# A change to a kernel

A Trainium2 kernel in raw Bass. Each change is traced through the code before it is run; then its result is given, and at the end why.

## The inputs

From the reference program:

~~~python
kernel_name = 'mk_decoder_preln_d4_seqx_r8_54ed21'
~~~

The reference program's inputs, by name, type and shape:

~~~text
x: float32 [4, 256, 256]
ctx_2048: float32 [4, 256, 256]
L0_attn_Wq: float32 [256, 512]
L0_attn_Wk: float32 [256, 256]
L0_attn_Wv: float32 [256, 256]
L0_attn_Wo: float32 [512, 256]
L0_ffn_up_kernel: float32 [256, 1024]
L0_ffn_up_bias: float32 [1024]
L0_ffn_down_kernel: float32 [1024, 256]
L0_ffn_down_bias: float32 [256]
L1_attn_ln1_g: float32 [256]
L1_attn_ln1_b: float32 [256]
L1_attn_ln2_g: float32 [256]
L1_attn_ln2_b: float32 [256]
L1_attn_tm_w: float32 [256]
L1_attn_tm_u: float32 [256]
L1_attn_tm_mu_r: float32 [256]
L1_attn_tm_mu_k: float32 [256]
L1_attn_tm_mu_v: float32 [256]
L1_attn_tm_Wr: float32 [256, 256]
L1_attn_tm_Wk: float32 [256, 256]
L1_attn_tm_Wv: float32 [256, 256]
L1_attn_tm_Wout: float32 [256, 256]
L1_attn_cm_mu_r: float32 [256]
L1_attn_cm_mu_k: float32 [256]
L1_attn_cm_Wr: float32 [256, 256]
L1_attn_cm_Wk: float32 [256, 256]
L1_attn_cm_Wv: float32 [256, 256]
L1_xattn_gamma: float32 []
L1_ffn_down_w: float32 [256, 128]
L1_ffn_down_b: float32 [128]
L1_ffn_up_w: float32 [128, 256]
L1_ffn_up_b: float32 [256]
L1_ffn_router_w: float32 [256, 8]
L1_ffn_router_b: float32 [8]
L1_ffn_shared_w1: float32 [128, 128]
L1_ffn_shared_b1: float32 [128]
L1_ffn_shared_w2: float32 [128, 128]
L1_ffn_shared_b2: float32 [128]
L1_ffn_core_w: float32 [256, 256]
L1_ffn_core_b: float32 [256]
L1_ffn_e0_w1: float32 [128, 128]
L1_ffn_e0_b1: float32 [128]
L1_ffn_e0_w2: float32 [128, 128]
L1_ffn_e0_b2: float32 [128]
L1_ffn_e1_w1: float32 [128, 256]
L1_ffn_e1_b1: float32 [256]
L1_ffn_e1_w2: float32 [256, 128]
L1_ffn_e1_b2: float32 [128]
L1_ffn_e2_w1: float32 [128, 384]
L1_ffn_e2_b1: float32 [384]
L1_ffn_e2_w2: float32 [384, 128]
L1_ffn_e2_b2: float32 [128]
L1_ffn_e3_w1: float32 [128, 512]
L1_ffn_e3_b1: float32 [512]
L1_ffn_e3_w2: float32 [512, 128]
L1_ffn_e3_b2: float32 [128]
L1_ffn_e4_w1: float32 [128, 128]
L1_ffn_e4_b1: float32 [128]
L1_ffn_e4_w2: float32 [128, 128]
L1_ffn_e4_b2: float32 [128]
L1_ffn_e5_w1: float32 [128, 256]
L1_ffn_e5_b1: float32 [256]
L1_ffn_e5_w2: float32 [256, 128]
L1_ffn_e5_b2: float32 [128]
L1_ffn_e6_w1: float32 [128, 384]
L1_ffn_e6_b1: float32 [384]
L1_ffn_e6_w2: float32 [384, 128]
L1_ffn_e6_b2: float32 [128]
L1_ffn_e7_w1: float32 [128, 512]
L1_ffn_e7_b1: float32 [512]
L1_ffn_e7_w2: float32 [512, 128]
L1_ffn_e7_b2: float32 [128]
L2_attn_wq: float32 [256, 256]
L2_attn_wk: float32 [256, 64]
L2_attn_wv: float32 [256, 64]
L2_attn_wo: float32 [256, 256]
L2_ffn_router_w: float32 [16, 256]
L2_ffn_w_gate: float32 [16, 256, 176]
L2_ffn_w_up: float32 [16, 256, 176]
L2_ffn_w_down: float32 [16, 176, 256]
L2_ffn_sh_gate: float32 [256, 704]
L2_ffn_sh_up: float32 [256, 704]
L2_ffn_sh_down: float32 [704, 256]
L2_ffn_sh_gate_w: float32 [256, 1]
L3_attn_wq: float32 [256, 256]
L3_attn_wk: float32 [256, 64]
L3_attn_wv: float32 [256, 64]
L3_attn_wo: float32 [256, 256]
L3_xattn_w: float32 [256]
L3_xattn_u: float32 [256]
L3_ffn_W_up: float32 [1024, 256]
L3_ffn_W_gate: float32 [1024, 256]
L3_ffn_W_down: float32 [256, 1024]
~~~

## The kernel

This version passes the check below. Parts that the changes do not touch are left out, as marked.

~~~python
from contextlib import ExitStack
import numpy as np
import concourse.bass as bass
from concourse import mybir
F32 = mybir.dt.float32
BF16 = mybir.dt.bfloat16
U32 = mybir.dt.uint32
ALU = mybir.AluOpType
ACT = mybir.ActivationFunctionType
AX = mybir.AxisListType.X
P = 128
B, T, D = 4, 256, 256
TT = B * T // P
KD = D // P
CH = 512
NCH = B * T // CH
TPC = CH // P
# ... lines 18 to 52 left out
A_AT, A_N = columns(A_SIZES)
B_AT, B_N = columns(B_SIZES)
L_AT, L_N = columns(L_SIZES)
# ... lines 56 to 84 left out
        first = d % 2 == 0 if paired else d < hd // 2
# ... lines 86 to 110 left out
def build_decoder(nc, x, ctx, wa, wb, wl, w2s, w2u, w2d, vec, rowv, const, out):
    es = ExitStack()
    def sb(name, shape, dt=F32):
        return es.enter_context(nc.sbuf_tensor(name, shape, dt))
    def sem(name):
        return es.enter_context(nc.semaphore(name))
    X = sb("X", [P, TT, D])
    H = sb("H", [P, TT, D])
# ... lines 119 to 121 left out
    WA = sb("WA", [P, A_N])
# ... lines 123 to 129 left out
    WB = wb_store.enter_context(nc.sbuf_tensor("WB", [P, B_N], F32))
    PS = es.enter_context(nc.psum_tensor("PS", [P, 8, 512], F32))
# ... lines 132 to 139 left out
    wB = lambda name, k=None: part(WB, B_AT, name, k)
    wL = lambda name, k=None: part(WA, L_AT, name, k)
# ... lines 142 to 165 left out
    S = {n: sem(n) for n in names}
    done = dict.fromkeys(names, 0)
# ... lines 168 to 175 left out
    for name, (before, ended) in OVER.items():
        S[name] = S[before]
        done[name] = ended
# ... lines 179 to 182 left out
    def loads(sp):
# ... lines 184 to 186 left out
        last = A_AT["wr"][0]
        first = A_AT["o0"][0]
# ... lines 189 to 206 left out
    def warm(pe, bank, n):
        for _ in range(n):
            pe.matmul(PS[:, bank, :].rearrange("p (a n) -> p a n", a=4), identb[:],
                      identb[:].rearrange("p (a n) -> p a n", a=1).to_broadcast([P, 4, P]), start=True, stop=True)
    def norm_steps(st, src, dst, dstT=None, first=False, rows=None, pre=None, copies=None, parts=None, tbank=None, begun=True):
# ... lines 212 to 220 left out
        tbank = tbank or (lambda g: g)
        two = lambda g: slice(2 * g, 2 * g + 2)
        turned = lambda g: PS[:, tbank(g), :].rearrange("p (k n) -> p k n", k=KD)
        left = lambda g: dstT(slice(0, KD), g)
        split = lambda j, g: parts[:, j, :, g * 256:(g + 1) * 256]
        def begin():
# ... lines 227 to 234 left out
        def columns(eng, g):
# ... lines 236 to 239 left out
        def tokens(eng, g):
            eng.wait_ge(S["normed"], d["normed"] + 2 * g + 2)
        def measure(dve, g):
# ... lines 243 to 253 left out
        def apply(dve, g):
# ... lines 255 to 260 left out
        def rest_of(dve, g):
            dve.wait_ge(S["part_first"], d["part_first"] + g + 1)
            dve.tensor_tensor(left(g), turned(g), split(0, g), ALU.subtract).then_inc(S["part_rest"], 1)
        def third(dve, g):
# ... lines 265 to 276 left out
        def vector_rest(dve):
# ... lines 278 to 304 left out
        def root(act, g):
# ... lines 306 to 309 left out
        def copy(act, g):
# ... lines 311 to 313 left out
            else:
                act.activation(split(0, g), turned(g), ACT.Copy).then_inc(S["part_first"], 1)
        def second(act, g):
            act.wait_ge(S["part_rest"], d["part_rest"] + g + 1)
            act.activation(split(1, g), left(g), ACT.Copy).then_inc(S["part_second"], 1)
# ... lines 319 to 328 left out
        def product(pe, g):
            lhs, rhs, nk = rows
            for t in (2 * g, 2 * g + 1):
                for k in range(nk):
                    last = pe.matmul(PS[:, 4 + g, t % 2 * D:(t % 2 + 1) * D], lhs(k, t), rhs(k), start=k == 0, stop=k == nk - 1)
                last.then_inc(S["o_proj"], 1)
        def turn(pe, g):
            if first and g == 0:
                pe.wait_ge(S["ident_in"], 16)
            tokens(pe, g)
            for k in range(KD):
                for j in range(2):
                    last = pe.transpose(PS[:, tbank(g), k * 256 + j * P:k * 256 + (j + 1) * P],
                                        dst[:, 2 * g + j, k * P:(k + 1) * P], ident)
            last.then_inc(S["turned"], 1)
# ... lines 344 to 350 stand in the diff
            ps = PS[:, 4 + g, :].rearrange("p (t n) -> p t n", t=2)
            if gate is None:
                link(dve, dve.tensor_tensor(v, ps, v, ALU.add), "dve_chain")
# ... lines 354 to 359 left out
    BEGUN = 2
    def to_HT(k, g):
        return HT[:, k, g * 256:(g + 1) * 256]
    def capped_attention(QT, KT, V, wo, scale, softcap, after):
# ... lines 364 to 368 left out
        with ExitStack() as st:
            def tmp(name, shape, dt=F32):
                return st.enter_context(nc.sbuf_tensor(name + tag, shape, dt))
# ... lines 372 to 380 left out
            with nc.Block() as block:
                @block.tensor
                def _(pe):
                    def score(p):
# ... lines 385 to 387 left out
                        for n in range(2):
                            for h in range(2):
# ... lines 390 to 392 left out
                                last = pe.matmul(scores(p)[:, h, n * T:n * T + T - n * P], k, q, start=True, stop=True,
                                                 skip_group_check=True, tile_position=(at, 0))
                        last.then_inc(S["cap_scores"], 1)
                    def product(g):
# ... lines 397 to 404 left out
                        for what in range(2):
                            for n in range(2):
                                for s in range(4):
                                    at = 32 * s
                                    src = PT[:, (2 * g + s // 2) % 6, s % 2, n * T:n * T + T - n * P]
                                    if what == 0:
                                        lhs = V[:, 2 * b + n, (u // 2) * P + at:(u // 2) * P + at + 32]
                                        last = pe.matmul(values(g)[at:at + 32, n * P:T], lhs, src, start=n == 0, stop=n == 1,
                                                         skip_group_check=True, tile_position=(0, at))
                                    else:
                                        last = pe.matmul(sums(b)[at:at + 32, n * P:T], ones8[:, u, :], src,
                                                         start=u == 0 and n == 0, stop=u == UNITS - 1 and n == 1,
                                                         skip_group_check=True, tile_position=(0, at))
# ... lines 418 to 504 left out
    def shifted_attention(hd, causal, scale, queries, keys, values, output, gamma=None, norm=None, ready=None, prepare=None,
# ... lines 506 to 514 left out
        with ExitStack() as st:
            def tmp(name, shape, dt=F32):
                return st.enter_context(nc.sbuf_tensor(name + tag, shape, dt))
# ... lines 518 to 520 left out
            if r == 1:
                M4, R4, S4 = (tmp(x, [P, 2, 2, 4]) for x in ("MA", "MB", "MC"))
                MR = tmp("MR", [P, 2, T], BF16)
# ... lines 524 to 533 left out
            turned = PS[:, 2, 0:P].bitcast(BF16)
# ... lines 535 to 1037 left out
    def project_paired(w, hd, V, spread, arrived=None, begun=None, **norm_of):
# ... lines 1039 to 1136 left out
    def grouped_attention(layer, w, hd, scale, arrived=None, turned=False, copies=None, **norm_of):
        QT = HT
        st = ExitStack()
# ... lines 1140 to 1158 left out
    def self_attention(layer, w, nq, hd, scale, softcap, arrived, beside):
        st = ExitStack()
        QT = st.enter_context(nc.sbuf_tensor(f"QT{layer}", [P, nq, B * T], F32))
        KT = st.enter_context(nc.sbuf_tensor(f"KT{layer}", [P, 2, B * T], F32))
        V = st.enter_context(nc.sbuf_tensor(f"V{layer}", [P, TT, D], F32))
        project(w, nq, hd, QT, KT, V, beside, arrived, first=masks)
        norm = norm_steps(st, X, H)
# ... lines 1166 to 1238 left out
        turn = {m + 2: m for m in range(early)}
# ... lines 1240 to 1284 left out
        return dict(begin=begin, tensor=beside_tensor, vector=beside_vector, scalar=beside_scalar, turn=turned_over, copy=copied)
# ... lines 1286 to 1299 left out
                    def go_up(i, c):
                        if i == 0:
                            norm["columns"](pe, 2 * c + 1)
                        if i >= 1:
                            pe.wait_ge(S["act_out"], d["act_out"] + NCH * (i - 1) + c + 1)
                        for k in range(KD):
                            for j in range(3):
                                last = pe.matmul(PS[:, 2 * c + 1, :], up(i, k), parts[:, j, k, c * CH:(c + 1) * CH],
                                                 start=k == 0 and j == 0, stop=k == KD - 1 and j == 2)
                        last.then_inc(S["up_ps"], 1)
# ... lines 1310 to 1315 left out
                    def last_down(c):
                        for j, name in enumerate(("pr_first", "pr_second", "pr_third")):
                            pe.wait_ge(S[name], d[name] + NCH * (n - 1) + c + 1)
                            for q in range(TPC):
                                last = down_step(n - 1, c, q, j)
                        last.then_inc(S["down_ps"], 1)
                    def down_step(i, c, q, j):
                        t = c * TPC + q
                        return pe.matmul(PS[:, 4 + t // 2, (t % 2) * D:(t % 2 + 1) * D], AP_[:, j, c, q * P:(q + 1) * P],
                                         down(i), start=False, stop=i == n - 1 and j == 2, skip_group_check=True)
# ... lines 1326 to 1351 left out
                        dve.tensor_tensor(AP_[:, 2, m % NCH], a, AP_[:, 1, m % NCH], ALU.subtract).then_inc(S["pr_third"], 1)
# ... lines 1353 to 1389 left out
    def mixing():
# ... lines 1391 to 1393 left out
        with ExitStack() as st:
# ... lines 1395 to 1401 left out
            EK = tmp("EK", [P, KD, B * T])
# ... lines 1403 to 1414 left out
            with nc.Block() as block:
# ... lines 1416 to 1531 left out
                def _(pe):
# ... lines 1533 to 1539 left out
                    def product(g, n, w, bank):
# ... lines 1541 to 1639 left out
                def _(act):
                    def root(which, g, at):
# ... lines 1642 to 1673 left out
                    def gates(g):
# ... lines 1675 to 1686 left out
                    for g in range(B + 3):
                        if g < B:
                            keep(g)
                        if 1 <= g <= B:
                            root(1, g - 1, 2)
                        if 3 <= g <= B + 2:
                            pad_second(g - 3)
                        if g == 5:
                            squares(0)
                            gates(0)
                    for g in range(1, B):
                        squares(g)
                        gates(g)
                    for g in range(B):
# ... lines 1701 to 1707 stand in the diff
        owner = [e for e in range(E1) for _ in range(FB1[e])]
        work = [(f, c) for f in (NF, *range(NF)) for c in range(NCH)]
        NWK = len(work)
        CORE = (2, 3, 6, 7)
        with ExitStack() as st:
            def tmp(name, shape, dt=F32):
                return st.enter_context(nc.sbuf_tensor(name + tag, shape, dt))
            G, LG, PRB, RK = (tmp(x, [P, TT, E]) for x in ("G", "LG", "PRB", "RK"))
            r1, r2 = (tmp(x, [P, TT]) for x in ("ra", "rb"))
            GT, GH, MT = (tmp(x, [P, B * T]) for x in ("GT", "GH", "MT"))
            C1, C2 = (MT[:, j * TT * E * E:(j + 1) * TT * E * E].rearrange("p (t e f) -> p t e f", t=TT, e=E) for j in range(2))
            GB = tmp("GB", [P, E, B * T])
            cc = tmp("cc", [P, 4])
            bsum = tmp("bsum", [P, D])
# ... lines 1722 to 1727 stand in the diff
            with nc.Block() as block:
                @block.sync
                def _(sp):
                    sp.wait_ge(S["gates_copied"], d["gates_copied"] + 1)
                    sp.dma_start(gate_rows[0:E, :], GT[0:E, :]).then_inc(S["gates_sent"], 16)
                    sp.wait_ge(S["gates_sent"], d["gates_sent"] + 16)
# ... lines 1734 to 1737 left out
                def _(pe):
                    def go_up(n):
                        f, c = work[n]
                        if n < 2:
                            pe.wait_ge(S["narrow_gelu"], c + 1)
                        else:
                            pe.wait_ge(S["act_out"], d["act_out"] + n - 1)
                        w = wB("w1")[:, f * P:(f + 1) * P] if f < NF else wB("sh1")
                        pe.matmul(PS[:, n % 2, :], w, GH[:, c * CH:(c + 1) * CH], start=True, stop=True).then_inc(S["up_ps"], 1)
                    def go_down(n):
                        f, c = work[n]
                        pe.wait_ge(S["mult_out"], d["mult_out"] + n + 1)
                        w = wB("w2")[:, f * P:(f + 1) * P] if f < NF else wB("sh2")
                        pe.matmul(PS[:, 4 + c, :], w, HB[:, n % 4, :], start=n < NCH, stop=n >= NWK - NCH
                                  ).then_inc(S["down_ps"], 1)
# ... lines 1753 to 1775 left out
                    route(1).then_inc(S["route_logits"], 1)
# ... lines 1777 to 1779 left out
                    warm(pe, 5, 8)
                    pe.wait_ge(S["gates"], d["gates"] + 1)
                    for t in range(TT):
                        last = pe.transpose(PS[0:E, 4 + t // 4, (t % 4) * P:(t % 4 + 1) * P], G[:, t, :], ident)
                    last.then_inc(S["turned"], 1)
# ... lines 1785 to 1787 left out
                    for n in range(NWK):
                        if n + 2 < NWK:
                            go_up(n + 2)
# ... lines 1791 to 1802 stand in the diff
                        act.wait_ge(S["narrow"], c + 1)
                        act.activation(GH[:, c * CH:(c + 1) * CH], PS[:, 2 + c, :], ACT.Gelu, bias=vv("b_down1")
                                       ).then_inc(S["narrow_gelu"], 1)
                    narrow_gelu(0)
                    norm["copy"](act, 2)
                    norm["copy"](act, 3)
                    act.wait_ge(S["dve_mark"], d["dve_mark"] + 1)
                    act.activation(PRB[:], PRB[:], ACT.Exp).then_inc(S["act_mark"], 1)
                    act.wait_ge(S["dve_mark"], d["dve_mark"] + 2)
                    act.activation(LG[:], LG[:], ACT.Exp).then_inc(S["act_mark"], 1)
                    narrow_gelu(1)
                    act.activation(GX, HT[:], ACT.Gelu).then_inc(S["core_gelu"], 1)
                    for n, (f, c) in enumerate(work):
                        act.wait_ge(S["up_ps"], d["up_ps"] + n + 1)
                        if n >= 4:
# ... lines 1818 to 1823 stand in the diff
                    norm["tokens"](pool, TT // 2 - 1)
                    pool.wait_ge(S["row_sum"], 1)
                    pool.wait_ge(S["gates"], d["gates"] + 1)
                    row = bsum[:].rearrange("p (a n) -> p a n", a=1).to_broadcast([P, TT, D])
                    pool.tensor_tensor(X[:], X[:], row, ALU.add).then_inc(S["row_added"], 1)
                @block.vector
                def _(dve):
                    L = lambda ins: link(dve, ins, "dve_chain")
                    def add(g):
                        dve.wait_ge(S["o_proj"], d["o_proj"] + g + 1)
                        v = X[:, 2 * g:2 * g + 2, :]
                        ps = PS[:, CORE[g], :].rearrange("p (t n) -> p t n", t=2)
                        dve.tensor_tensor(v, ps, v, ALU.add).then_inc(S["x_added"], 1)
# ... lines 1837 to 1839 left out
                    dve.wait_ge(S["route_logits"], d["route_logits"] + 1)
# ... lines 1841 to 1843 left out
                    dve.tensor_tensor(PRB[:], LG[:], wide(r1), ALU.subtract).then_inc(S["dve_mark"], 1)
                    dve.wait_ge(S["act_mark"], d["act_mark"] + 1)
# ... lines 1846 to 1849 left out
                    dve.tensor_tensor(LG[:], PRB[:], wide(r2), ALU.subtract).then_inc(S["dve_mark"], 1)
# ... lines 1851 to 1859 left out
                    dve.wait_ge(S["act_mark"], d["act_mark"] + 2)
# ... lines 1861 to 1863 left out
                    dve.tensor_tensor(G[:], LG[:], wide(r2), ALU.mult).then_inc(S["gates"], 1)
                    dve.wait_ge(S["turned"], d["turned"] + 1)
                    dve.tensor_copy(GT[0:E, :].rearrange("p (a n) -> p a n", a=2), PS[0:E, 4:6, :]).then_inc(S["gates_copied"], 1)
# ... lines 1867 to 1871 left out
                    for n, (f, c) in enumerate(work):
# ... lines 1873 to 1876 left out
                        dve.wait_ge(S["act_out"], d["act_out"] + n + 1)
                        if n >= 4:
                            dve.wait_ge(S["down_ps"], d["down_ps"] + n - 3)
                        if f < NF:
                            ins = dve.scalar_tensor_tensor(HB[:, n % 4, :], HA[:, n % 4, :], gelu_b1[:, f:f + 1],
                                                           GB[:, owner[f], c * CH:(c + 1) * CH], ALU.subtract, ALU.mult)
# ... lines 1883 to 1898 stand in the diff
        PAIRS = TT * TOP2
        reused = {"placed": "cap_tanh", "weighed": "cap_exp", "built": "cap_masked", "located": "cap_pv", "coded": "cap_scores",
                  "hidden_turned": "cap_copied", "hidden_copied": "cap_wide"}
        for name, before in reused.items():
            S[name] = S[before]
            done[name] = done[before]
        with ExitStack() as st:
            def tmp(name, shape, dt=F32):
                return st.enter_context(nc.sbuf_tensor(name + tag, shape, dt))
# ... lines 1908 to 1912 left out
            AO, MO = (tmp(x, [P, NCH, CH]) for x in ("AO", "MO"))
# ... lines 1914 to 1956 left out
            with nc.Block() as block:
# ... lines 1958 to 1985 left out
                def _(pe):
                    def go_up(i, c, halves=(0, 1)):
                        if 0 in halves:
                            if c == 0:
                                pe.wait_ge(S[f"w_slot{i % RING2}"], 16 * (i // RING2 + 1))
                            if i == FRONT:
                                pe.wait_ge(S["mult_out"], d["mult_out"] + routed(NBLK - 1))
                            elif i >= 1:
                                pe.wait_ge(S["mult_out"], d["mult_out"] + units(i - 1, c))
                        last_half = 0 if i == NSH - 1 else 1
                        for half in halves:
                            if half > last_half:
                                continue
                            for k in range(KD):
                                last = pe.matmul(PS[:, 2 * c + half, :], chunk(i, half)[:, k * P:(k + 1) * P],
                                                 HT[:, k, c * CH:(c + 1) * CH], start=k == 0, stop=k == KD - 1)
                            if half == last_half:
                                last.then_inc(S["up_ps"], 1)
                    def go_down(i, c):
# ... lines 2005 to 2007 left out
                        for j in range(TPC):
                            t = c * TPC + j
                            last = pe.matmul(PS[:, 4 + t // 2, (t % 2) * D:(t % 2 + 1) * D], MO[:, c, j * P:(j + 1) * P],
                                             chunk(i, 2), start=i in (0, FRONT) and t % 2 == 0, stop=i in (FRONT - 1, NSH - 1),
                                             skip_group_check=True)
# ... lines 2013 to 2019 left out
                    def count(pe):
# ... lines 2021 to 2024 left out
                        for t in range(1, TT):
                            pe.matmul(PS[:, 7, t * E2:n], ones[:], m[:, 0:(TT - t) * E2], start=False, stop=t == TT - 1,
                                      skip_group_check=True)
                        for t in range(TT):
                            last = pe.matmul(PS[:, 7, n:n + E2], ones[:], m[:, t * E2:(t + 1) * E2], start=False, stop=t == TT - 1,
                                             skip_group_check=True)
# ... lines 2031 to 2129 left out
                def _(act):
# ... lines 2131 to 2138 left out
                    def turned(b):
# ... lines 2140 to 2186 left out
                def _(dve):
# ... lines 2188 to 2195 left out
                        dve.tensor_tensor(MO[0:n, c], ps, AO[0:n, c], ALU.mult).then_inc(S["mult_out"], 1)
# ... lines 2197 to 2202 left out
                        dve.tensor_tensor(HID[:, b % 2, 0:I2], up_bank(b)[:, I2:2 * I2], AE[:, b % 2], ALU.mult).then_inc(S["mult_out"], 1)
# ... lines 2204 to 2222 left out
                    dve.tensor_tensor(PRB, LB, wide(r1), ALU.subtract).then_inc(S["dve_mark"], 1)
# ... lines 2224 to 2245 left out
                    dve.tensor_copy(CNT[:], PS[:, 7, 0:(TT + 1) * E2]).then_inc(S["gates_copied"], 1)
# ... lines 2247 to 2322 left out
                    for g in range(BEGUN):
                        if g == 0:
                            dve.wait_ge(S["down_ps"], d["down_ps"] + units(NSH - 1, 0))
# ... lines 2326 to 2329 left out
                def _(pool):
                    def gather(b):
                        j = b % RINGX
                        if b >= RINGX:
                            pool.wait_ge(S["turned"], d["turned"] + b - RINGX + 1)
# ... lines 2335 to 2344 left out
                    for b in range(NBLK):
                        if b + RINGX + AHEAD < NBLK:
                            gather(b + RINGX + AHEAD)
# ... lines 2348 to 2354 stand in the diff
                return st.enter_context(nc.sbuf_tensor(name + tag, shape, dt))
            O, PN, QN = (tmp(x, [P, KD, B, T + 1]) for x in ("O", "PN", "QN"))
            KEEP, EK, EV, AO, EN, NV = (tmp(x, [P, KD, B, T]) for x in ("KEEP", "EK", "EV", "AO", "EN", "NV"))
# ... lines 2358 to 2363 stand in the diff
            old = lambda a, b: a[:, :, b, 0:T]
            pair = lambda bank: PS[:, bank, :].rearrange("p (k t) -> p k t", k=KD)
            dens, nums = (lambda b: pair(b % 2)), (lambda b: pair(2 + b % 2))
            with nc.Block() as block:
                @block.vector
                def _(dve):
                    def gaps(b):
                        norm["columns"](dve, b)
# ... lines 2372 to 2388 left out
                    def olds(b):
                        dve.wait_ge(S["old_exp"], b + 1)
                        dve.wait_ge(S["totals"], 2 * KD * b + KD)
                        dve.tensor_tensor(EK[:, :, b, :], AO[:, :, b, :], old(QN, b), ALU.mult).then_inc(S["old_sums"], 1)
                        if b == 0:
                            dve.wait_ge(S["totals"], 2 * KD * (b + 1))
                            dve.tensor_tensor(KEEP[:, :, b, :], AO[:, :, b, :], old(PN, b), ALU.mult).then_inc(S["old_values"], 1)
# ... lines 2396 to 2411 left out
                    norm["apply"](dve, 2)
                    gaps(1)
                    norm["apply"](dve, 3)
                    for b in range(B):
# ... lines 2416 to 2418 left out
                            gaps(2)
                        else:
                            quotients(b - 1)
# ... lines 2422 to 2427 stand in the diff
                        pool.wait_ge(S["new_exp"], b + 1)
                        if b:
                            pool.wait_ge(S["old_sums"], b + 1)
                            pool.wait_ge(S["totals"], 2 * KD * (b + 1))
                            pool.tensor_tensor(KEEP[:, :, b, :], AO[:, :, b, :], old(PN, b), ALU.mult).then_inc(S["old_values"], 1)
# ... lines 2433 to 2439 left out
                def _(act):
                    def exps(b):
# ... lines 2442 to 2449 left out
                        def exp(n):
                            a, name = ((KEEP, "keep_exp"), (EK, "key_exp"), (AO, "old_exp"), (EN, "new_exp"))[n]
# ... lines 2452 to 2455 left out
                        exp(1)
                        excess(((AO, 1.0, u), (EN, -1.0, nu)))
                        exp(2)
# ... lines 2459 to 2465 stand in the diff
                    exps(0)
                    norm["copy"](act, 2)
                    exps(1)
                    norm["copy"](act, 3)
                    exps(2)
                    copy(0)
# ... lines 2472 to 2477 stand in the diff
                        pe.wait_ge(S["old_sums"], b + 1)
                        pe.wait_ge(S["new_exp"], b + 1)
                        if b >= 2:
# ... lines 2481 to 2491 left out
                    def turn(b):
                        for j in range(2):
                            pe.matmul(PS[:, 4 + b, j * D:(j + 1) * D], ident, X[:, 2 * b + j, :], start=j == 0, stop=False,
                                      skip_group_check=True)
                        pe.wait_ge(S["quotients"], b + 1)
                        for j in range(2):
                            for k in range(KD):
                                last = pe.matmul(PS[:, 4 + b, j * D + k * P:j * D + (k + 1) * P], EV[:, k, b, j * P:(j + 1) * P], ident,
                                                 start=False, stop=True, skip_group_check=True)
                        last.then_inc(S["turned"], 1)
                    norm["tensor"](pe)
                    sums(0)
                    for b in range(1, B):
# ... lines 2505 to 2512 stand in the diff
        at = L_N + RING2 * 3 * D
        exact = [a.bitcast(BF16) for a in (WA[:, at:at + 1024], mats[0][:, 0:1024], mats[0][:, 1024:2048])]
        pieces = [(j, slice(m * CH, (m + 1) * CH)) for j in range(3) for m in range(NPC)]
        rs = sb("rs", [P, 3 * NPC])
        total = sb("total", [P, 4])
        SC = sb("SC", [P, 4])
        th = sb("th", [P, 2, 4])
# ... lines 2520 to 2525 left out
        def over_partitions(pe, at):
            pe.wait_ge(S["abs_sums"], len(pieces))
            pe.matmul(at[:, 0:len(pieces)], cst("ones"), rs[:], start=False, stop=True, skip_group_check=True).then_inc(S["abs_total"], 1)
        def scales(dve, at):
# ... lines 2530 to 2532 left out
            L(dve.tensor_scalar(SC[:, 0:3], total[:, 0:3], 1.0 / (F3 * D), 1e-8, ALU.mult, ALU.add))
            L(dve.tensor_scalar(th[:, 0, 0:3], SC[:, 0:3], 0.5, None, ALU.mult))
            L(dve.tensor_scalar(th[:, 1, 0:3], SC[:, 0:3], -0.5, None, ALU.mult))
        def replace(dve, scratch, n):
            if n < len(pieces):
                j, c = pieces[n]
                w = mats[j][:, c]
# ... lines 2540 to 2546 stand in the diff
        with ExitStack() as st:
            def tmp(name, shape, dt=F32):
# ... lines 2549 to 2555 stand in the diff
                def _(pe):
                    def go_up(i, c):
                        if i == 0:
                            norm["columns"](pe, 2 * c + 1)
                        if i >= 1:
                            pe.wait_ge(S["mult_out"], d["mult_out"] + NCH * (i - 1) + c + 1)
                        for half, w in enumerate((up, gate)):
                            for k in range(KD):
                                for j in range(3):
                                    last = pe.matmul(PS[:, 2 * c + half, :], w[:, k, i * P:(i + 1) * P],
                                                     parts[:, j, k, c * CH:(c + 1) * CH], start=k == 0 and j == 0,
                                                     stop=k == KD - 1 and j == 2)
                        last.then_inc(S["up_ps"], 1)
# ... lines 2569 to 2580 stand in the diff
                        warm(pe, 3, 4)
# ... lines 2582 to 2595 stand in the diff
                            act.wait_ge(S["mult_out"], d["mult_out"] + NCH * (i - 1) + c + 1)
                        act.activation(AO[:, c], PS[:, 2 * c, :], ACT.Silu, scale=SC[:, 0:1]).then_inc(S["act_out"], 1)
                    def first(i, c):
                        act.wait_ge(S["mult_out"], d["mult_out"] + NCH * i + c + 1)
                        if i >= 1:
                            act.wait_ge(S["down_ps"], d["down_ps"] + NCH * (i - 1) + c + 1)
                        act.activation(MP[:, 0, c], MO[:, c], ACT.Copy).then_inc(S["pr_first"], 1)
                    def second(i, c):
# ... lines 2604 to 2610 stand in the diff
                            silu(*work[m + 1])
# ... lines 2612 to 2618 stand in the diff
                        if i >= 1:
                            dve.wait_ge(S["pr_third"], d["pr_third"] + m - NCH)
                        dve.scalar_tensor_tensor(MO[:, c], PS[:, 2 * c + 1, :], SC[:, 1:2], AO[:, c], ALU.mult, ALU.mult
                                                 ).then_inc(S["mult_out"], 1)
                    def rest_of(i, c):
                        dve.wait_ge(S["pr_first"], d["pr_first"] + NCH * i + c + 1)
                        dve.tensor_tensor(MO[:, c], MO[:, c], MP[:, 0, c], ALU.subtract).then_inc(S["pr_rest"], 1)
                    def third(i, c):
                        dve.wait_ge(S["pr_second"], d["pr_second"] + NCH * i + c + 1)
                        dve.tensor_tensor(MP[:, 2, c], MO[:, c], MP[:, 1, c], ALU.subtract).then_inc(S["pr_third"], 1)
# ... lines 2629 to 2635 left out
                    for g in range(TT // 2):
                        if g % 2 == 0:
                            dve.wait_ge(S["down_ps"], d["down_ps"] + NCH * (n - 1) + g // 2 + 1)
                        v = X[:, 2 * g:2 * g + 2, :]
                        ps = PS[:, 4 + g, :].rearrange("p (t n) -> p t n", t=2)
                        dve.scalar_tensor_tensor(v, ps, SC[:, 2:3], v, ALU.mult, ALU.add).then_inc(S["x_added"], 1)
                @block.sync
                def _(sp):
                    for g in range(TT // 2):
                        sp.wait_ge(S["x_added"], d["x_added"] + g + 1)
                        sp.dma_start(tok(out)[:, 2 * g:2 * g + 2, :], X[:, 2 * g:2 * g + 2, :]).then_inc(S["out_done"], 16)
# ... lines 2647 to 2649 left out
    def cross16(copied, following):
# ... lines 2651 to 2653 left out
        def copies(act, g):
            norm["tokens"](act, g)
            masked_heads(act, stores["queries"], H[two(g)], hd, two(g)).then_inc(S["heads_copied"], 1)
# ... lines 2657 to 2665 left out
        left, norm = copied(copies)
# ... lines 2667 to 2674 left out
        left.close()
    def layers():
        left, norm, QT = self_attention(0, {"q": wA("q0", KD), "k": wA("k0", KD),
                                  "v": wA("v0", KD), "o": wA("o0", 4)}, 4, 32, D ** -0.5, softcap=50.0,
                              arrived=(S["a_in"], 16), beside=quantise_fp4())
        split = QT[:].rearrange("p j n -> p (j n)").bitcast(BF16)[:, 0:3 * KD * B * T].rearrange("p (i k n) -> p i k n", i=3, k=KD)
        following = norm_steps(None, X, H, to_HT, tbank=lambda g: (1, 3, 0, 2)[g], parts=split)
        cross_attention(32, norm=norm, following=following)
        mlp(F0 // P, up=lambda i, k: up0[:, k, i * P:(i + 1) * P], down=lambda i: dn0[:, i, :], bias=vv("b_up0"), norm=following)
        left.close()
# ... lines 2685 to 2703 stand in the diff
    k = w.shape[0] // P
    return w.reshape(k, P, -1).transpose(1, 0, 2).reshape(P, -1)
def column_of(v):
    return v.reshape(-1, P).T
# ... lines 2708 to 2716 left out
def layout(i):
# ... lines 2718 to 2732 left out
    gate, up = wide(n["L2_ffn_sh_gate"]), wide(n["L2_ffn_sh_up"])
    down = np.concatenate([n["L2_ffn_sh_down"], np.zeros((pad, D), np.float32)])
    halves = lambda w: w.reshape(KD, P, NSH, P).transpose(2, 1, 0, 3).reshape(NSH, P, KD * P)
    w2s = np.ascontiguousarray(np.concatenate([halves(gate), halves(up), down.reshape(NSH, P, D)], axis=2))
    both = w2s[NSH - 1, :, 0:2 * KD * P].reshape(P, 2, KD, P)
# ... lines 2738 to 2763 left out
~~~

## The check

Each version is built for the chip and then run in the instruction-level simulator with its race detector on. The run must end, and the outputs must be finite and agree with the reference within bounds. A version can fail by a data race, a semaphore race, a deadlock, NaN or inf, wrong values, a read of memory that it has not written, or a refusal by the build. The simulator fills memory that was never written with NaN and refuses most reads of bytes that still belong to an earlier tile.

## Change 1, to the kernel above

~~~diff
--- before.py
+++ after.py
@@ -344,7 +344,7 @@
         def tensor(pe):
             for g in range(G):
                 turn(pe, g)
-        return dict(rest_of=rest_of, parts=parts, vector_rest=vector_rest, scalar_rest=scalar_rest, begin=begin, root=root, copy=copy, measure=measure, apply=apply, vector=vector, scalar=scalar, tensor=tensor, product=product, turn=turn, columns=columns, tokens=tokens)
+        return dict(rest_of=rest_of, third=third, second=second, parts=parts, vector_rest=vector_rest, scalar_rest=scalar_rest, begin=begin, root=root, copy=copy, measure=measure, apply=apply, vector=vector, scalar=scalar, tensor=tensor, product=product, turn=turn, columns=columns, tokens=tokens)
     def add_sums(gate=None):
         def pre(dve, g):
             v = X[:, 2 * g:2 * g + 2, :]
@@ -1701,7 +1701,7 @@
                         root(2, g, 3)
             done["stats"] += 3 * TT
             done["moments"] += 3 * TT
-    def experts1(norm):
+    def experts1(norm, following):
         E = E1
         NF = sum(FB1)
         tag = str(nc.next_id())
@@ -1722,6 +1722,12 @@
             HA, HB = (tmp(x, [P, 4, CH]) for x in ("HA", "HB"))
             GX = H[:].rearrange("p t d -> p (t d)").rearrange("p (k n) -> p k n", k=KD)
             d = dict(done)
+            for name, k in (("gates_sent", 16), ("gates_copied", 1), ("gates", 1), ("turned", 1), ("route_logits", 1), ("act_mark", 2),
+                            ("up_ps", NWK), ("act_out", NWK), ("mult_out", NWK), ("down_ps", NWK), ("dve_mark", 4),
+                            ("o_proj", TT // 2 + TT), ("x_added", TT // 2 + TT)):
+                done[name] += k
+            following["begin"]()
+            last_bank = lambda t: PS[:, t % 4, t // 4 * D:(t // 4 + 1) * D]
             wide = lambda a: a[:].rearrange("p (t e) -> p t e", e=1).to_broadcast([P, TT, E])
             logits = PS[:, 4, 0:TT * E].rearrange("p (t e) -> p t e", e=E)
             router = wB("router", KD)
@@ -1791,12 +1797,16 @@
                         if n == 0:
                             pe.wait_ge(S["gates_copied"], d["gates_copied"] + 1)
                         go_down(n)
-                    pe.wait_ge(S["dve_mark"], d["dve_mark"] + 3)
+                    pe.wait_ge(S["x_added"], d["x_added"] + TT // 2)
                     for t in range(TT):
-                        if t >= 4:
-                            pe.wait_ge(S["x_added"], d["x_added"] + TT // 2 + t - 3)
-                        pe.matmul(PS[:, t % 4, 0:D], MT[:, t * P:(t + 1) * P], wB("up"), start=True, stop=True
+                        if t % TPC == 0:
+                            pe.wait_ge(S["dve_mark"], d["dve_mark"] + 3 + t // TPC)
+                        pe.matmul(last_bank(t), MT[:, t * P:(t + 1) * P], wB("up"), start=True, stop=True
                                   ).then_inc(S["o_proj"], 1)
+                    warm(pe, 6, 4)
+                    for g in range(BEGUN):
+                        following["turn"](pe, g)
+                        warm(pe, 6, 4)
                 @block.scalar
                 def _(act):
                     def narrow_gelu(c):
@@ -1818,6 +1828,10 @@
                             act.wait_ge(S["mult_out"], d["mult_out"] + n - 3)
                         b = vv("b1")[:, f:f + 1] if f < NF else vv("b_sh1")
                         act.activation(HA[:, n % 4, :], PS[:, n % 2, :], ACT.Gelu, bias=b).then_inc(S["act_out"], 1)
+                    for g in range(BEGUN):
+                        following["root"](act, g)
+                    for g in range(BEGUN):
+                        following["copy"](act, g)
                 @block.gpsimd
                 def _(pool):
                     pool.tensor_tensor(bsum[:], rv("b_up1"), rv("b_core"), ALU.add).then_inc(S["row_sum"], 1)
@@ -1883,16 +1897,22 @@
                         else:
                             ins = dve.tensor_scalar(HB[:, n % 4, :], HA[:, n % 4, :], 0.1, None, ALU.mult)
                         ins.then_inc(S["mult_out"], 1)
-                    dve.wait_ge(S["down_ps"], d["down_ps"] + NWK)
-                    dve.tensor_scalar(MT[:].rearrange("p (a n) -> p a n", a=2), PS[:, 4:6, :], cc[:, 2:3], None,
-                                      ALU.add).then_inc(S["dve_mark"], 1)
-                    for t in range(TT):
+                    def add_last(t):
                         dve.wait_ge(S["o_proj"], d["o_proj"] + TT // 2 + t + 1)
-                        dve.tensor_tensor(X[:, t, :], X[:, t, :], PS[:, t % 4, 0:D], ALU.add).then_inc(S["x_added"], 1)
-            for name, k in (("gates_sent", 16), ("gates_copied", 1), ("gates", 1), ("turned", 1), ("route_logits", 1), ("act_mark", 2),
-                            ("up_ps", NWK), ("act_out", NWK), ("mult_out", NWK), ("down_ps", NWK), ("dve_mark", 3),
-                            ("o_proj", TT // 2 + TT), ("x_added", TT // 2 + TT)):
-                done[name] += k
+                        dve.tensor_tensor(X[:, t, :], X[:, t, :], last_bank(t), ALU.add).then_inc(S["x_added"], 1)
+                    for c in range(NCH):
+                        dve.wait_ge(S["down_ps"], d["down_ps"] + NWK - NCH + c + 1)
+                        dve.tensor_scalar(MT[:, c * CH:(c + 1) * CH], PS[:, 4 + c, :], cc[:, 2:3], None, ALU.add
+                                          ).then_inc(S["dve_mark"], 1)
+                    for g in range(BEGUN):
+                        add_last(2 * g)
+                        add_last(2 * g + 1)
+                        dve.wait_ge(S["x_added"], d["x_added"] + TT // 2 + 2 * g + 2)
+                        following["measure"](dve, g)
+                    for g in range(BEGUN):
+                        following["apply"](dve, g)
+                    for t in range(2 * BEGUN, TT):
+                        add_last(t)
     def experts2(norm, following, sums, over_partitions, scales, replace):
         tag = str(nc.next_id())
         FRONT = 3
@@ -2348,7 +2368,7 @@
                         pool.wait_ge(S["evacuated"], d["evacuated"] + b + 1)
                         pool.indirect_dma_start(chosen, bass.IndirectOffsetOnAxis(DEST[:, b:b + 1], 0), YB[:, b % RINGE, :], None,
                                                 bounds_check=SPARE_ROW - 1, oob_is_err=False).then_inc(S[f"out_slot{b % RINGE}"], 16)
-    def wkv_scan(left, norm):
+    def wkv_scan(left, norm, following):
         tag = str(nc.next_id())
         with ExitStack() as st:
             def tmp(name, shape, dt=F32):
@@ -2358,6 +2378,9 @@
             nw, nu = (tmp(x, [P, KD]) for x in ("nw", "nu"))
             d = dict(done)
             done["dve_chain"] += 5
+            done["turned"] += B
+            done["x_added"] += B
+            following["begin"]()
             K = HT[:].rearrange("p k (b t) -> p k b t", t=T)
             V = CXT[:].rearrange("p k (b t) -> p k b t", t=T)
             w, u = vv("w3"), vv("u3")
@@ -2422,6 +2445,9 @@
                         if b == 1:
                             gaps(3)
                     quotients(B - 1)
+                    for g in range(BEGUN):
+                        dve.wait_ge(S["x_added"], d["x_added"] + g + 1)
+                        following["measure"](dve, g)
                 @block.gpsimd
                 def _(pool):
                     for b in range(B):
@@ -2459,7 +2485,8 @@
                         exp(3)
                     def copy(b):
                         act.wait_ge(S["turned"], d["turned"] + b + 1)
-                        act.activation(X[:, 2 * b:2 * b + 2, :], PS[:, 4 + b, :].rearrange("p (t n) -> p t n", t=2), ACT.Copy)
+                        act.activation(X[:, 2 * b:2 * b + 2, :], PS[:, 4 + b, :].rearrange("p (t n) -> p t n", t=2), ACT.Copy
+                                       ).then_inc(S["x_added"], 1)
                     norm["copy"](act, 0)
                     norm["root"](act, 3)
                     norm["copy"](act, 1)
@@ -2472,6 +2499,8 @@
                     exps(3)
                     for b in range(1, B):
                         copy(b)
+                    for g in range(BEGUN):
+                        following["root"](act, g)
                 @block.tensor
                 def _(pe):
                     def sums(b):
@@ -2505,8 +2534,6 @@
                         sums(b)
                         turn(b - 1)
                     turn(B - 1)
-            done["turned"] += B
-        left.close()
     def ternary():
         mats = [wL(x) for x in ("up3", "gate3", "dn3")]
         NPC = 2048 // CH
@@ -2540,7 +2567,7 @@
                 link(dve, dve.tensor_scalar(scratch, w, th[:, 1, j:j + 1], None, ALU.is_lt), "dve_chain")
                 link(dve, dve.scalar_tensor_tensor(exact[j][:, c], w, th[:, 0, j:j + 1], scratch, ALU.is_gt, ALU.subtract), "dve_chain")
         return exact, SC, sums, over_partitions, scales, replace
-    def ternary_mlp(exact, SC, parts):
+    def ternary_mlp(exact, SC, norm):
         up, gate = (a.rearrange("p (k n) -> p k n", k=KD) for a in exact[0:2])
         down = exact[2].rearrange("p (i n) -> p i n", n=D)
         n = F3 // P
@@ -2549,7 +2576,7 @@
                 return st.enter_context(nc.sbuf_tensor(name, shape, dt))
             AO, MO = tmp("AO3", [P, NCH, CH]), tmp("MO3", [P, NCH, CH])
             MP = tmp("MP3", [P, 3, NCH, CH], BF16)
-            norm = norm_steps(st, X, H, to_HT, parts=parts, tbank=lambda g: 4 + g)
+            parts = norm["parts"]
             d = dict(done)
             with nc.Block() as block:
                 @block.tensor
@@ -2569,12 +2596,20 @@
                     def go_down(i, c):
                         pe.wait_ge(S["pr_third"], d["pr_third"] + NCH * i + c + 1)
                         for q in range(TPC):
-                            t = c * TPC + q
                             for j in range(3):
-                                last = pe.matmul(PS[:, 4 + t // 2, (t % 2) * D:(t % 2 + 1) * D], MP[:, j, c, q * P:(q + 1) * P],
-                                                 down[:, i, :], start=i == 0 and t % 2 == 0 and j == 0, stop=i == n - 1 and j == 2,
-                                                 skip_group_check=True)
+                                last = down_step(i, c, q, j)
                         last.then_inc(S["down_ps"], 1)
+                    def last_down(c):
+                        for j, name in enumerate(("pr_first", "pr_second", "pr_third")):
+                            pe.wait_ge(S[name], d[name] + NCH * (n - 1) + c + 1)
+                            for q in range(TPC):
+                                last = down_step(n - 1, c, q, j)
+                        last.then_inc(S["down_ps"], 1)
+                    def down_step(i, c, q, j):
+                        t = c * TPC + q
+                        return pe.matmul(PS[:, 4 + t // 2, (t % 2) * D:(t % 2 + 1) * D], MP[:, j, c, q * P:(q + 1) * P],
+                                         down[:, i, :], start=i == 0 and t % 2 == 0 and j == 0, stop=i == n - 1 and j == 2,
+                                         skip_group_check=True)
                     warm(pe, 3, 8)
                     for g in range(TT // 2):
                         norm["turn"](pe, g)
@@ -2582,14 +2617,14 @@
                     warm(pe, 3, 6)
                     for c in range(NCH):
                         go_up(0, c)
-                    for i in range(n):
+                    for i in range(n - 1):
                         for c in range(NCH):
-                            if i + 1 < n:
-                                go_up(i + 1, c)
+                            go_up(i + 1, c)
                             go_down(i, c)
+                    for c in range(NCH):
+                        last_down(c)
                 @block.scalar
                 def _(act):
-                    norm["scalar"](act)
                     def silu(i, c):
                         act.wait_ge(S["up_ps"], d["up_ps"] + NCH * i + c + 1)
                         if i >= 1:
@@ -2604,7 +2639,18 @@
                         act.wait_ge(S["pr_rest"], d["pr_rest"] + NCH * i + c + 1)
                         act.activation(MP[:, 1, c], MO[:, c], ACT.Copy).then_inc(S["pr_second"], 1)
                     work = [(i, c) for i in range(n) for c in range(NCH)]
+                    norm["copy"](act, 0)
+                    norm["copy"](act, 1)
+                    norm["second"](act, 0)
+                    norm["root"](act, 2)
+                    norm["second"](act, 1)
+                    norm["root"](act, 3)
+                    act.activation(AO[:, 0, 0:1], SC[:, 0:1], ACT.Silu)
+                    norm["copy"](act, 2)
+                    norm["copy"](act, 3)
+                    norm["second"](act, 2)
                     silu(*work[0])
+                    norm["second"](act, 3)
                     for m, w in enumerate(work):
                         first(*w)
                         if m + 1 < len(work):
@@ -2612,7 +2658,20 @@
                         second(*w)
                 @block.vector
                 def _(dve):
-                    norm["vector"](dve)
+                    for g in range(BEGUN):
+                        norm["apply"](dve, g)
+                    norm["measure"](dve, 2)
+                    norm["rest_of"](dve, 0)
+                    norm["rest_of"](dve, 1)
+                    norm["third"](dve, 0)
+                    norm["measure"](dve, 3)
+                    norm["third"](dve, 1)
+                    norm["apply"](dve, 2)
+                    norm["apply"](dve, 3)
+                    for g in (2, 3):
+                        norm["rest_of"](dve, g)
+                    for g in (2, 3):
+                        norm["third"](dve, g)
                     def mult(i, c):
                         m = NCH * i + c + 1
                         dve.wait_ge(S["act_out"], d["act_out"] + m)
@@ -2685,19 +2744,22 @@
         mixing()
         following = norm_steps(None, X, H, to_HT, tbank=lambda g: 4 + g)
         cross_attention(32, gamma=rv("gamma"), loads=late_loads, following=following)
-        experts1(following)
+        first = norm_steps(None, X, H, to_HT, tbank=lambda g: 4 + g, begun=False)
+        experts1(following, first)
         wb_store.close()
         exact, SC, *scale_work = ternary()
         following = norm_steps(None, X, H, to_HT, tbank=lambda g: 2 + g, begun=False)
         cross16(lambda copies: grouped_attention(2, {"q": wL("q2", KD), "k": wL("k2", KD),
-                                  "v": wL("v2", KD), "o": wL("o2", KD)}, 8, 8 ** -0.5, arrived=(S["late_in"], 16), copies=copies), following)
+                                  "v": wL("v2", KD), "o": wL("o2", KD)}, 8, 8 ** -0.5, arrived=(S["late_in"], 16), copies=copies, begun=first), following)
         second = norm_steps(None, X, H, to_HT, tbank=lambda g: (0, 1, 6, 7)[g], begun=False, pre=add_sums(SGC))
         experts2(following, second, *scale_work)
         left, norm = grouped_attention(3, {"q": wL("q3", KD), "k": wL("k3", KD),
                                   "v": wL("v3", KD), "o": wL("o3", KD)}, 16, 0.25, turned=True, begun=second)
-        wkv_scan(left, norm)
-        parts = sb("parts", [P, 3, KD, B * T], BF16)
-        ternary_mlp(exact, SC, parts)
+        parts = left.enter_context(nc.sbuf_tensor("parts", [P, 3, KD, B * T], BF16))
+        last = norm_steps(None, X, H, to_HT, parts=parts, tbank=lambda g: 4 + g, begun=False)
+        wkv_scan(left, norm, last)
+        ternary_mlp(exact, SC, last)
+        left.close()
     layers()
     es.close()
 def blocks(w):
~~~

### Trace

1. Hunks in order.
- `norm_steps` also returns `third` and `second`.
- `experts1` takes `following`. The `done` updates move ahead of the block, `dve_mark` goes from 3 to 4, and `following["begin"]()` is called. `last_bank(t)` is bank `t % 4`, columns `t // 4 * D` onward.
- PE tail: the `x_added` wait for `t >= 4` is removed and one wait on `x_added` at `d + 4` is added. Two `dve_mark` waits, `warm` on bank 6, and two `turn` calls into banks 4 and 5.
- ACT tail: `root` and `copy` for g = 0, 1.
- DVE tail: `MT` is written per chunk from banks 4 and 5; `add_last`, `measure` and `apply` are interleaved.
- `wkv_scan`: `turned` and `x_added` are counted early, `copy` increments `x_added`, and `measure` and `root` run for g = 0, 1. `left.close()` moves out.
- `ternary_mlp`: takes a begun norm, gains `last_down`, explicit norm orders on ACT and DVE, and a one-column `Silu` into `AO[:, 0, 0:1]`.
- `layers`: `first`, `last`, and `parts` allocated in `left`.

2. Constants: TT = 1024/128 = 8, NCH = 2, TPC = 4, D = 256, BEGUN = 2. A PSUM bank holds 512 fp32 columns.

3. `last_bank(t)` by hand:
- t = 0: bank 0, columns 0:256. t = 3: bank 3, columns 0:256.
- t = 4: bank 0, columns 256:512. t = 5: bank 1, columns 256:512. t = 7: bank 3, columns 256:512.

Every region is distinct and inside its bank. Each matmul has `start=True, stop=True`, so t = 4 clears the written-bits of bank 0 but not its data, and nothing accumulates onto t = 0 later. The values are right.

4. Semaphore counts in `experts1`.
- `dve_mark`: two increments in routing (`PRB`, `LG`), then one per chunk, at d+3 and d+4, a total of 4 as entered. PE waits on d+3 at t = 0 for `MT[:, 0:512]` and d+4 at t = 4 for `MT[:, 512:1024]`. Both match the columns read.
- `down_ps`: `work` ends on (NF-1, 0), (NF-1, 1), so chunk c closes at n = NWK-2+c with count NWK-1+c. The wait is `NWK - NCH + c + 1` = NWK-1+c, which agrees. The DVE read of bank 4 may overlap the last write to bank 5, a different bank.
- `x_added`: four core adds give d+1..d+4, and `add_last` for t gives d+5+t. The wait before `measure(g)` is d+4+2g+2, that is d+6 and d+8, the two tiles of the group.

5. Are the first writes to banks 0 to 3 ordered after earlier readers? Banks 2 and 3 are read by `add(g)` through `CORE`, and `pe.wait_ge(S["x_added"], d["x_added"] + TT // 2)` covers them. Banks 0 and 1 are read by the ACT `Gelu` of n = NWK-2 and NWK-1. PE has passed `mult_out >= d+NWK` in the last `go_down`, and that DVE step waited on `act_out >= d+NWK`. Closed by those two waits.

6. What went with the removed wait? The old line `pe.wait_ge(S["x_added"], d["x_added"] + TT // 2 + t - 3)` held matmul t until the DVE add of tile t-4, in the same bank, had completed. In the new loop the only waits are `x_added >= d+4` before the loop and `dve_mark >= d + 3 + t // TPC`. The question is whether the write of t = 4 and the read of t = 0 in bank 0 are ordered in either direction.
- PE: matmul t = 0 writes bank 0, columns 0:256, and raises `o_proj` to d+5. Matmul t = 4 waits on `dve_mark >= d+4` and writes bank 0, columns 256:512, all 128 partitions.
- DVE: the `tensor_scalar` for c = 1 raises `dve_mark` to d+4. The next instruction is `add_last(0)`, which waits on `o_proj >= d + 4 + 0 + 1` = d+5 only and reads `last_bank(0)` on all 128 partitions.
- Write after read: the d+4 increment comes from the instruction before `add_last(0)`, so it says nothing about that read being finished.
- Read after write: d+5 is the completion of matmul t = 0. Matmul t = 4 would be d+9.

Neither access waits for the other. Matmul t = 4 waits for the c = 1 instruction, and `add_last(0)` stands right behind that instruction on DVE, so they may overlap in time.

7. The same holds on the later trips. `add_last(1)` waits on d+6 and reads bank 1 while t = 5 writes it. `add_last(2)` at d+7 pairs with t = 6, and `add_last(3)` at d+8 with t = 7; `measure(0)` stands before those two, but its wait on `x_added` counts DVE's own increments. From `add_last(4)` on, the waits d+9 to d+12 cover both writes of the bank.

8. Do disjoint columns make this safe? The Trainium skill, page "PSUM — Partial Sum Buffer", states that a TensorE write and a VectorE read on the same bank and quadrant collide even at different addresses, and that guarding has to be by bank and quadrant. Here the quadrants are all four on both sides. The pair in step 6 is an unordered PSUM bank conflict in bank 0, with the same shape in banks 1 to 3.

9. Remaining PE tail of `experts1`. `warm(pe, 6, 4)` writes bank 6, read by `add(2)`, covered by the d+4 wait on `x_added`. `turn(g)` writes bank 4+g after `tokens` waits on `normed`, which `apply` is taken to raise; its body is left out. PE has also passed `dve_mark >= d+4`, the completion of the DVE reads of banks 4 and 5. The bodies of `begin`, `measure`, `root` and `copy` are left out.

10. `wkv_scan`. `copy(b)` raises `x_added` to d+b+1, four in all as entered. `measure(g)` waits on d+g+1 for `X[:, 2g:2g+2]`. DVE reaches it after `quotients(B - 1)`, so the PE turns and the copies can finish without a cycle. `left` stays open, so `parts` (3·2·1024·2 = 12288 bytes per partition) lives beside its tensors; their sizes are left out and no total can be formed.

11. `ternary_mlp`. `last_down(c)` waits on each part at d + 2(n-1) + c + 1 before reading `MP[:, j, c]`; `start` is set only at i = 0, even t, j = 0. Norm order: ACT `copy` 0, 1 need `apply` 0, 1, which lead on DVE; `second(0)` needs `rest_of(0)`; `root(2)` follows `measure(2)`; `third(1)` needs `second(1)`, which precedes `root(3)`. No cycle appears. The one-column `Silu` writes `AO[:, 0, 0:1]` with no increment, and `silu(0, 0)` writes it again on ACT three instructions later. That is a possible same-engine write pair, met much later.

12. Weighing. The missing order between matmul t = 4 and `add_last(0)` in bank 0 of `experts1` holds on every schedule and comes before `wkv_scan` and `ternary_mlp`. The `AO` pair ranks second and is of the same kind. A space refusal from `parts` cannot be shown from the printed lines. The forecast is a data race, reported as a PSUM bank conflict.

Verdict before the run: it fails with a data race (chance of passing: 17 in 100).

### Result

The version failed with a data race.

~~~text
PsumBankConflict: PSUM bank conflict (core 0): PE WRITE(PS) and the earlier DVE READ(PS) both use PSUM bank 0, partitions 0-31, and nothing orders them: the earlier instruction is DVE instruction #719 and engine PE is only synchronized with DVE instructions through #718.
Prior Instruction I-5281 : DVE TensorTensor wait:S[o_proj]>=5 out=[dt.float32@X_set:[[2048, 128], [1, 256]]] in=[dt.float32@X_set:[[2048, 128], [1, 256]], dt.float32@PS_set:[[4096, 128], [1, 256]]] op=AluOpType.add  update:S[x_added]++1
Current Instruction I-4902 :  PE Matmult wait:S[dve_mark]>=4 out=[dt.float32@PS_set+256:[[4096, 128], [1, 256]]] in=[dt.float32@WB_set+256:[[6416, 128], [1, 256]], dt.float32@MT4643_set+512:[[1024, 128], [1, 128]]] start_tensor_calc=True stop_tensor_calc=True tile_size=(128, 128) tile_position=(0, 0)  update:S[o_proj]++1
~~~

## Trying a fix

Step 6 found this fault: I-4902 is matmul t = 4, released by `dve_mark` at 4, and DVE instruction #719 is `add_last(0)`, waiting for `o_proj` at 5. PE knows DVE only through #718. The per-tile `x_added` wait must return; it also closes step 7's pairs.

~~~diff
--- before.py
+++ after.py
@@ -1802,4 +1802,6 @@
                         if t % TPC == 0:
                             pe.wait_ge(S["dve_mark"], d["dve_mark"] + 3 + t // TPC)
+                        if t >= 4:
+                            pe.wait_ge(S["x_added"], d["x_added"] + TT // 2 + t - 3)
                         pe.matmul(last_bank(t), MT[:, t * P:(t + 1) * P], wB("up"), start=True, stop=True
                                   ).then_inc(S["o_proj"], 1)
~~~

The waits become d+5 to d+8 for t = 4 to 7, exactly the completions of `add_last(0)` to `add_last(3)`. Those adds need only matmuls 0 to 3, and the printed DVE order puts them before `add_last(4)`, so no cycle is expected. No count changes. The remaining risk is a second fault: the unsignalled `Silu` into `AO`, the space for `parts`, or a left-out norm body. A pass is more likely than not. Chance of passing: 80 in 100.

The patched version passed the check.

The pass confirms that the returned wait orders the write of matmul t = 4 after the read of `add_last(0)`, and it cures the fault; the patched version was not run on a chip. Matmul t, for t from 4 to 7, now waits for the adds through tile t - 4; matmul 4 may still overlap the adds of tiles 1 to 3, which read other banks. "must return" is too strong: one wait for `x_added` at d+8 before matmul t = 4 would also order the four pairs (not run). "need only matmuls 0 to 3" omits `measure(0)`, which stands before `add_last(2)` on DVE and whose body is left out.

## Why change 1 failed

Before the change, the `t >= 4` wait on `x_added` protected each reused bank. The rule comes from the Trainium skill, "PSUM — Partial Sum Buffer": two engines on one bank and quadrant collide even at disjoint columns, so the column split of `last_bank` cannot replace that wait. A chip is harmed when the two accesses overlap: `PSUM_COLLISION` is raised and the read can return wrong data (not run).

The trace in hindsight. The forecast was right, by the real cause. Steps 6 and 8 decided it: the first found the unordered pair and the second supplied the rule. Step 11 miscounts: `silu(0, 0)` is the fourth ACT call after the one-column `Silu`, not the third, since `copy` 2, `copy` 3 and `second` 2 stand between them. Step 12 was wrong to rank that pair as a second fault of the same kind: `second` 2 waits on `part_rest`, raised by `rest_of` 2 after the `part_first` increment of `copy` 2, which follows the one-column `Silu` on ACT. Steps 9, 10 and 11 rested on left-out bodies (`begin`, `measure`, `root`, `copy`, `apply`, `third`). The patched version keeps the one-column `Silu` into `AO[:, 0, 0:1]` and `parts` in `left`, so the checker accepts that write pair and the build has the space. The conflicts in banks 1 to 3 from step 7 were not reported (not run separately).

To carry over. When a change packs two matmul outputs into different columns of one PSUM bank and drops the wait that guarded reuse, check that each PE write is ordered against every VectorE or ScalarE read or write of that bank and quadrant, not only of the same columns.
